# A change to a kernel

A Trainium2 kernel in raw Bass. Each change is traced through the code before it is run; then its result is given, and at the end why.

## The inputs

From the reference program:

~~~python
kernel_name = 'mk_conv_seq_d4_conv_nhwc96_r2_2deded'
~~~

The reference program's inputs, by name, type and shape:

~~~text
x: float32 [8, 64, 64, 48]
L0_conv_w_qkv: float32 [48, 144]
L0_conv_b_qkv: float32 [144]
L0_conv_w_ln: float32 [48, 48]
L0_conv_b_ln: float32 [48]
L0_conv_bn_gamma: float32 [48]
L0_conv_bn_beta: float32 [48]
L0_conv_bn_mean: float32 [48]
L0_conv_bn_var: float32 [48]
L0_conv_w1: float32 [1, 1, 96, 96]
L0_conv_b1: float32 [96]
L0_conv_w2: float32 [3, 3, 96, 96]
L0_conv_b2: float32 [96]
L0_conv_w3: float32 [1, 1, 96, 48]
L0_conv_b3: float32 [48]
L1_conv_dw_kernel: float32 [3, 3, 1, 48]
L1_conv_dw_bias: float32 [48]
L1_conv_pw_kernel: float32 [1, 1, 48, 48]
L1_conv_pw_bias: float32 [48]
L1_conv_gamma: float32 [48]
L1_conv_beta: float32 [48]
L1_conv_moving_mean: float32 [48]
L1_conv_moving_var: float32 [48]
L2_conv_Wr: float32 [48, 4]
L2_conv_br: float32 [4]
L2_conv_Wpw: float32 [4, 48, 192]
L2_conv_bpw: float32 [4, 192]
L2_conv_Wdw: float32 [4, 3, 3, 192]
L2_conv_bdw: float32 [4, 192]
L2_conv_Wpwl: float32 [4, 192, 48]
L2_conv_bpwl: float32 [4, 48]
L2_conv_g1: float32 [192]
L2_conv_b1: float32 [192]
L2_conv_m1: float32 [192]
L2_conv_v1: float32 [192]
L2_conv_g2: float32 [192]
L2_conv_b2: float32 [192]
L2_conv_m2: float32 [192]
L2_conv_v2: float32 [192]
L2_conv_g3: float32 [48]
L2_conv_b3: float32 [48]
L2_conv_m3: float32 [48]
L2_conv_v3: float32 [48]
L3_conv_dw_kernel: float32 [3, 3, 1, 48]
L3_conv_dw_bias: float32 [48]
L3_conv_pw_kernel: float32 [1, 1, 48, 48]
L3_conv_pw_bias: float32 [48]
L3_conv_gamma: float32 [48]
L3_conv_beta: float32 [48]
L3_conv_moving_mean: float32 [48]
L3_conv_moving_var: float32 [48]
~~~

## The kernel

This version passes the check below. Parts that the changes do not touch are left out, as marked.

~~~python
from contextlib import ExitStack
import concourse.bass as bass
from concourse import mybir
F32 = mybir.dt.float32
F32R = mybir.dt.float32r
ALU = mybir.AluOpType
ACT = mybir.ActivationFunctionType
AX = mybir.AxisListType
IMAGES, H, W, C = 8, 64, 64, 48
C2 = 2 * C
TOKENS = H * W
PAIRS = H // 2
HALF = TOKENS // 2
WQ = 4
RUN = W // WQ
EXPERTS = 4
M = 192
M1 = 128
M2 = M - M1
TAPS = 9
WP = W + 2
BANK = 512
CHUNKS = TOKENS // BANK
PCHUNKS = HALF // BANK
ROWS = BANK // W
Q_AT, X_AT, K_AT, TOK = 0, C, 2 * C, 3 * C + 1
SUMS = 2 * C + 1
BN_EPS = 1e-3
SLOPE = 0.2
L0, L1, L3, L2 = 0, 1, 2, 3
# ... lines 31 to 40 left out
E_BOTTOM, E_OTHER, E_ALL = M1, M1 + M2, M1 + 3 * M2
# ... lines 42 to 47 stand in the diff
        assert len(readers) % 2 == 0
        self.banks, self.readers, self.first_free = banks, readers, first_free
    def bank(self, k):
        return self.banks[k % 2]
    def take(self, pe, image, k):
        sem, each, nth = self.readers[k - 2]
        if k >= 2:
            pe.wait_ge(sem, image * each + nth)
# ... lines 56 to 60 left out
        self.sem, self.each = sem, each
    def begin(self, engine, image):
        self.engine, self.image, self.k = engine, image, 0
# ... lines 64 to 69 left out
def columns(ap, offset, dims):
    return bass.AP(ap.tensor, ap.offset + offset, [list(ap.ap[0])] + [list(d) for d in dims])
# ... lines 72 to 74 left out
def conv_chain_kernel(nc, a, out):
    ctx = ExitStack()
    with ctx:
        def sb(name, shape, dt=F32):
            return ctx.enter_context(nc.sbuf_tensor(name, shape, dt))
        def sem(name):
            return ctx.enter_context(nc.semaphore(name))
# ... lines 82 to 85 left out
        ident = sb("ident", [128, 128])
        ones = sb("ones", [128, 128])
# ... lines 88 to 101 left out
        wt_h, wt_l = ({n: sb(f"wt_{part}{n}", [128, 5, C2], F32R) for n in (L1, L3)} for part in "hl")
# ... lines 103 to 110 left out
        msum, mean, mean_b = sb("msum", [C2, PCHUNKS]), sb("mean", [C2, 1]), sb("mean_b", [C2, 128])
# ... lines 112 to 124 stand in the diff
        v = sb("v", [C2, 2, BANK])
        a_parts = {n: sb(f"a_parts{n}", [128, 2, PAIRS + 2, WP], F32R) for n in (L1, L3)}
        a_h, a_l = ({n: a_parts[n][0:C2, part, :, :] for n in (L1, L3)} for part in range(2))
        b_parts = y1_parts[:, :, 1:PAIRS + 1, :]
        x2 = [sb(f"x2_{name}", [C2, HALF], F32R) for name in ("even", "odd")]
        x2_h, x2_l = y1_h[:, PAIRS + 1:H + 1, 1:W + 1], y1_l[:, PAIRS + 1:H + 1, 1:W + 1]
        h1a = sb("h1a", [128, H + 2, WP])
        h1b = sb("h1b", [128, PAIRS + 2, WP])
        dwa = sb("dwa", [128, H, W])
# ... lines 134 to 141 stand in the diff
        def scratch(partitions, width):
            at = scratch_used[0]
# ... lines 144 to 152 left out
        norm3, norm1 = scratch(C, C), scratch(M1, M)
# ... lines 154 to 156 left out
        banks = [ctx.enter_context(nc.psum_tensor(f"bank{n}", [128, BANK], F32)) for n in range(8)]
        norm_loaded = sem("norm_loaded")
        first_loaded, w2_loaded, loaded = sem("first_loaded"), sem("w2_loaded"), sem("loaded")
# ... lines 160 to 166 stand in the diff
        xcm_ready, squared, q4_ready, root_q, root_k = (sem(n) for n in ("xcm_ready", "squared", "q4_ready", "root_q", "root_k"))
# ... lines 168 to 175 stand in the diff
        mean_ready, rwz_ready, rw_ready = (sem(n) for n in ("mean_ready", "rwz_ready", "rw_ready"))
        tap1_ready = sem("tap1_ready")
        diag_ready, taps_done = sem("diag_ready"), sem("taps_done")
        h1b_ready, h1a_ready, h2_ready = (sem(n) for n in ("h1b_ready", "h1a_ready", "h2_ready"))
        v3_ready, ah3_ready, al3_ready = (sem(n) for n in ("v3_ready", "ah3_ready", "al3_ready"))
        sync_waits = sem("sync_waits")
        outc_ready, ot_ready, stored = sem("outc_ready"), sem("ot_ready"), sem("stored")
        attn_chain, attn2_chain = Chain(sem("attn_chain"), 5), Chain(sem("attn2_chain"), 2)
        weight_chain = Chain(sem("weight_chain"), 11)
# ... lines 185 to 193 left out
        ring_b = Ring(banks[2:4], [(v_ready, PCHUNKS, n + 1) for n in range(PCHUNKS)]
                      + [(x2_ready, PCHUNKS, n + 1) for n in range(PCHUNKS)]
# ... lines 196 to 202 stand in the diff
                      + [(outc_ready, PCHUNKS, n + 1) for n in range(PCHUNKS)]
                      + [(ot_ready, 4, n + 1) for n in range(4)], first_free=True)
        UNIT_ROWS = 2 * ROWS
        OTHER_UNITS = PAIRS // UNIT_ROWS
# ... lines 207 to 214 stand in the diff
                r0 = n * UNIT_ROWS
# ... lines 216 to 268 left out
        for par in range(2):
# ... lines 270 to 285 left out
        for r0, rows, src in ((U_BPW, EXPERTS, a["L2_conv_bpw"]), (U_BDW, EXPERTS, a["L2_conv_bdw"]),
                              (U_WDW, EXPERTS * TAPS, a["L2_conv_Wdw"].rearrange("e h w m -> (e h w) m"))):
# ... lines 288 to 294 stand in the diff
        def tokens(at, outer=()):
            return columns(tok[:, :, :, :], at, [*outer, [TOK, 2 * RUN], [1, C]])
        def token(par, i, at, n):
            return tok[:, par, i, at:at + n]
# ... lines 299 to 301 left out
        marks = {}
# ... lines 303 to 309 stand in the diff
            for n, tile in enumerate(cleared_tiles):
                nc.vector.memset(tile[:], 0.0).then_inc(cleared, 1)
            steps = [0]
            def step(instruction, name=None):
                instruction.then_inc(prep_dve, 1)
                steps[0] += 1
                dve.wait_ge(prep_dve, steps[0])
                if name is not None:
                    marks[name] = steps[0]
# ... lines 319 to 361 left out
            def prepare_conv2():
# ... lines 363 to 365 left out
                step(nc.vector.tensor_tensor(w2_l[:, :, :], w2_src, w2_h[:, :, :].bitcast(F32), ALU.subtract))
                for tile, rows in ((y1_parts, H + 2), (a_parts[L1], PAIRS + 2), (a_parts[L3], PAIRS + 2)):
# ... lines 368 to 373 stand in the diff
            def prepare_norms():
                dve.wait_ge(prep_pe, 10)
                step(nc.vector.tensor_copy(col96[:, :], banks[7][0:C2, 0:T_ROWS]))
                step(nc.vector.tensor_copy(colm[:, :, :], banks[6][:, 0:2 * 64].rearrange("p (c u) -> p c u", c=2)[:, :, 0:U_ROWS]), "columns")
                step(nc.vector.tensor_scalar_add(inv96[:, L1:], col96[:, T_VAR:T_VAR + 3], BN_EPS))
                step(nc.vector.tensor_scalar_add(invm[:, :, :], colm[:, :, U_VAR:U_VAR + 2], BN_EPS), "variances")
# ... lines 380 to 440 left out
            def norms_end(image):
                attn2_chain.begin(dve, image)
                dve.wait_ge(root_q, image + 1)
                attn2_chain(nc.vector.reciprocal(r[:, 0, :], s2[:, 0, :]))
                attn2_chain(nc.vector.tensor_tensor(r[:, 0, :], r[:, 0, :], u[:, 0, :], ALU.mult))
                q = tokens(Q_AT)
                nc.vector.tensor_tensor(q, q, columns(r[:, :, :], 0, [[1, 2 * RUN], [0, C]]), ALU.mult).then_inc(q_scaled, 1)
                attn2_chain.end()
# ... lines 449 to 461 left out
            def depthwise_at(image, place, steps=slice(None)):
                if image is not None:
                    done = sum(steps_at[:place])
                    chosen = range(done, done + steps_at[place])[steps]
                    depthwise(image, chosen.start, chosen.stop)
# ... lines 467 to 496 left out
            def conv1_out(image, f):
# ... lines 498 to 502 left out
                for k in range(BEFORE, CHUNKS + 1):
                    for n in expand_beside[k] if f is not None else ():
                        if n < 4:
                            h1b_rows(f, n)
# ... lines 507 to 538 stand in the diff
                    dve.wait_ge(ah1_ready, PCHUNKS * f + m - 1)
                x_in = columns(xcm[0:C2, :], m * ROWS * WQ, [[1, ROWS * WQ], [128, RUN]])
                nc.vector.scalar_tensor_tensor(
                    out=v[:, m % 2, :].rearrange("p (a b) -> p a b", b=RUN),
                    in0=ring_b.bank(B_W3 + m)[0:C2, :].rearrange("p (a b) -> p a b", b=RUN),
                    scalar=col0[:, Z_B3:Z_B3 + 1], in1=x_in, op0=ALU.add, op1=ALU.add).then_inc(v_ready, 1)
            def l1_low_part(f, m):
                dve.wait_ge(ah1_ready, PCHUNKS * f + m + 1)
                low_part(a_h[L1], a_l[L1], v, m).then_inc(al1_ready, 1)
            def low_part(hi, lo, src, m):
                rows = slice(m * ROWS + 1, (m + 1) * ROWS + 1)
# ... lines 550 to 552 left out
            def l3_low_part(b, m):
                dve.wait_ge(v3_ready, PCHUNKS * b + m + 1)
                dve.wait_ge(ah3_ready, PCHUNKS * b + m + 1)
                low_part(a_h[L3], a_l[L3], v, m).then_inc(al3_ready, 1)
# ... lines 557 to 563 stand in the diff
                nc.vector.tensor_reduce(mean[:, :], msum[:, :], axis=AX.X, op=ALU.add).then_inc(mean_sum, 1)
                dve.wait_ge(mean_sum, f + 1)
                nc.vector.tensor_scalar(mean_b[:, :], ones[0:C2, :], mean[:, 0:1], 1.0 / TOKENS, ALU.mult, ALU.mult)\
                    .then_inc(mean_ready, 1)
            def route(f):
                dve.wait_ge(rw_done, f + 1)
                nc.vector.tensor_tensor(rwz[:, :], ring_b.bank(B_RW)[:, 0:EXPERTS], br[:, :], ALU.add).then_inc(rwz_ready, 1)
# ... lines 571 to 575 left out
            def mix_weights(f):
# ... lines 577 to 581 left out
                mix(weight_chain, wk[:, :], wpw[:, :, :])
                parts = ((slice(0, M1), slice(0, M1)), (slice(E_OTHER, E_OTHER + M2), slice(M1, M)))
# ... lines 584 to 590 stand in the diff
                    wpl[:, :, :, :].rearrange("p e c f -> p e (c f)"))
                project_weight_chain.end()
                nc.vector.tensor_copy(pc[:, 0, C:C2], pk[:, 0, :]).then_inc(pc_ready, 1)
                for half in range(2):
                    nc.vector.tensor_scalar(pc[:, 1 + half, C:C2], pk[:, 1, :], mask_half[:, half:half + 1], None, ALU.mult)\
# ... lines 596 to 625 stand in the diff
                    conv1_weights(attn)
                conv1_out(attn, f)
                if attn is None:
# ... lines 629 to 644 left out
        def wait(sp, semaphore, value):
            if not isinstance(value, int) or value > 0:
                sp.wait_ge(semaphore, value)
# ... lines 648 to 666 stand in the diff
            below, above = slice(r0 + 2, r0 + rows + 2), slice(r0, r0 + rows)
            here, behind = slice(r0, r0 + rows), slice(r0 + 1, r0 + rows + 1)
# ... lines 669 to 698 left out
        def beside_l3(sp, b, l1_images):
            for half in range(2):
                wait(sp, l1_done, PCHUNKS * l1_images - 2 + 2 * half)
                chunks = 3 + half
                wait(sp, ah3_ready, PCHUNKS * b + chunks)
                wait(sp, al3_ready, PCHUNKS * b + chunks)
                copy_beside(sp, L3, half)
        @block.sync
        def _(sp):
            for dst, src in first_loads[0:NORM_LOADS]:
                sp.dma_start(dst, src).then_inc(norm_loaded, 16)
# ... lines 710 to 724 stand in the diff
                    dst = tile[:, :, :].bitcast(F32)
                    for to, frm in ((dst[C2:128, 0:3, :], src[0:BEHIND, :, :]), (dst[0:APART, 3, :], src[BEHIND:C2, 1, :]),
# ... lines 727 to 739 stand in the diff
            iteration(0, 1, None)
            with sp.Fori(1, IMAGES - 1) as f:
# ... lines 742 to 745 left out
            sp.wait_ge(stored, 16 * WQ * IMAGES)
# ... lines 747 to 771 left out
        def _(pe):
# ... lines 773 to 786 left out
            def prepare_columns():
# ... lines 788 to 790 left out
                for half in range(2):
                    nc.tensor.matmul(banks[6][half * M2:(half + 1) * M2, 64:64 + U_ROWS], tab192[:, M1:M],
                                     ident[0:U_ROWS, 0:U_ROWS], start=True, stop=True).then_inc(prep_pe, 1)
            def prepare_biases():
                pe.wait_ge(prep_dve, marks["columns"])
                for n, (layer, t) in enumerate(((L1, T_DWB1), (L3, T_DWB3))):
                    nc.tensor.matmul(banks[7][0:C2, 64 + n:65 + n], pw[layer][0:C, :], col96[0:C, t:t + 1],
                                     start=True, stop=True).then_inc(prep_pe, 1)
# ... lines 799 to 813 stand in the diff
                    for m in range(2):
                        i = 2 * n + m
                        last = nc.tensor.matmul(bank[:, m * 2 * C2:(m + 1) * 2 * C2], xcm[:, i * 128:(i + 1) * 128],
                                                qkw[:, :], start=True, stop=True)
# ... lines 818 to 824 stand in the diff
                        first, final = par == 0 and i == 0, par == 1 and i == RUN - 1
                        last = nc.tensor.matmul(bank[0:SUMS, 0:C], token(par, i, X_AT, SUMS), token(par, i, K_AT, C),
                                                start=first, stop=final)
                last.then_inc(g_done, 1)
            def attention_weights(image):
                bank = ring_a.take(pe, image, A_M2)
                pe.wait_ge(gt_ready, 2 * image + 2)
                nc.tensor.matmul(bank[0:C, 0:C2], gt[:, :], wva_aug[:, :], start=True, stop=True)
                nc.tensor.matmul(bank[0:C, C2:C2 + 1], gm[:, :], ones[0:SUMS, 0:1], start=True, stop=True).then_inc(m2_done, 1)
# ... lines 834 to 853 left out
            def conv2(image):
                for k in range(CHUNKS):
                    bank = ring_c.take(pe, image, C_2 + k)
                    for n, (wgt, src) in enumerate(((w2_h, y1_h), (w2_l, y1_h), (w2_h, y1_l))):
                        if k == 0 and n == 0:
                            pe.wait_ge(y1h_ready, CHUNKS * image + CHUNKS)
                        if k == 0 and n == 2:
                            pe.wait_ge(y1l_ready, POOL_CHUNKS * image + POOL_CHUNKS)
                            pe.wait_ge(y1l_last, image + 1)
                        for t in range(TAPS):
# ... lines 864 to 872 stand in the diff
                rows = y2[m % 2].rearrange("p (j b w) -> p j b w", b=2, w=W)
                for par in range(2):
                    last = nc.tensor.matmul(bank[0:C2, :], w3eo[:, par, :], rows[:, :, par, :], start=par == 0, stop=par == 1)
                last.then_inc(w3_done, 1)
            def pair_conv(image, layer, ring, first, done, chunks):
                for m in chunks:
                    bank = ring.take(pe, image, first + m)
                    if m % 2 == 0:
                        pe.wait_ge(b_copied[layer][m // 2], 16 * B_COPIES * (image + 1))
                    rows = slice(m * ROWS, (m + 1) * ROWS)
                    for n, (wgt, part) in enumerate(((wt_h, 0), (wt_l, 0), (wt_h, 1))):
                        own, beside = a_parts[layer][:, part, 1:PAIRS + 1, :], b_parts[:, part, :, :]
                        for kw in range(3):
# ... lines 886 to 893 stand in the diff
                pe.wait_ge(mean_ready, image + 1)
                nc.tensor.matmul(bank[:, 0:EXPERTS], mean_b[:, :], wr[:, :], start=True, stop=True).then_inc(rw_done, 1)
# ... lines 896 to 902 stand in the diff
                bank = ring_b.take(pe, image, B_HALO)
                half = PAIRS // 2
                expand_rows(bank[:, 0:W], E_OTHER, 0, slice(half, half + 1), True, True)
                expand_rows(bank[:, W:2 * W], E_BOTTOM, 1, slice(half - 1, half), True, True).then_inc(expand_done, 1)
            def expand(image, n):
                bank = ring_b.take(pe, image, B_E + n)
                par, g = n % 2, (n if n < 4 else n - 4) // 2
# ... lines 910 to 943 left out
            def out_tokens(image):
                for n in range(4):
# ... lines 946 to 948 left out
                    for m in range(4):
                        i = 4 * n + m
                        last = nc.tensor.transpose(bank[:, m * C2:(m + 1) * C2], outc[:, i::RUN], ident[0:C2, 0:C2])
# ... lines 952 to 998 stand in the diff
# ... lines 999 to 1001 left out
            with pe.Fori(1, IMAGES - 1) as f:
                iteration(f, f + 1, f - 1)
# ... lines 1004 to 1010 stand in the diff
            act.wait_ge(prep_dve, marks["variance"])
            nc.scalar.activation(inv96[:, L0:L0 + 1], inv96[:, L0:L0 + 1], ACT.Sqrt).then_inc(prep_act, 1)
            act.wait_ge(prep_dve, marks["attention"])
            def x_out(image, chunks):
                for n in chunks:
# ... lines 1016 to 1023 stand in the diff
                        dst = columns(tok[:, :, :, :], 2 * n * TOK + at, [[TOK, 2], [RUN * TOK, 2], [1, C]])
                        nc.scalar.activation(dst, src[:, :, :, s, :], ACT.Square).then_inc(squared, 1)
            def fourth_powers(image):
                act.wait_ge(squared, 16 * image + 16)
                nc.scalar.activation(q4.rearrange("p (n c) -> p n c", c=C), tokens(Q_AT), ACT.Square).then_inc(q4_ready, 1)
            def root_of_q(image):
                act.wait_ge(norm_q, image + 1)
                nc.scalar.activation(s2[:, 0, :], s2[:, 0, :], ACT.Sqrt).then_inc(root_q, 1)
# ... lines 1032 to 1038 stand in the diff
                        if k >= 2:
                            act.wait_ge(conv1_done, CHUNKS * image + k - 1)
                        nc.scalar.activation(xq[0:C2, k % 2, :], ring_a.bank(A_XQ + k)[0:C2, :], ACT.Copy).then_inc(xq_ready, 1)
                    if image is not None and k > 0:
                        act.wait_ge(conv1_done, CHUNKS * image + k)
                        if k > Y1_BUFFERS:
# ... lines 1045 to 1056 stand in the diff
                    act.wait_ge(h1a_ready, H1A_WRITES * (image + 1))
                nc.scalar.activation(dst, tap_input(n, 0), ACT.Identity, bias=dyn[:, Y_DWB + c:Y_DWB + c + 1],
                                     scale=dyn[:, Y_DW + c * TAPS:Y_DW + c * TAPS + 1]).then_inc(tap1_ready, 1)
# ... lines 1060 to 1063 left out
            def conv2_slope(f, back):
                if back is not None:
# ... lines 1066 to 1071 stand in the diff
                                         ring_c.bank(C_2 + k)[0:C2, :], ACT.Identity, bias=b2s[:, 0:1], scale=SLOPE)\
                        .then_inc(y2_slope, 1)
                    if back is not None:
                        for n in {2: (4,), 3: (5,)}.get(k, ()):
# ... lines 1076 to 1083 stand in the diff
            def high_part(hi, src, m):
                return nc.scalar.activation(hi[:, m * ROWS + 1:(m + 1) * ROWS + 1, 1:W + 1],
                                            src[:, m % 2, :].rearrange("p (j w) -> p j w", w=W), ACT.Relu)
            def project_affine(b, l1_images, m):
                act.wait_ge(project_done, PCHUNKS * b + m + 1)
                if m < 2:
                    act.wait_ge(al1_ready, PCHUNKS * l1_images + m - 1)
                else:
                    act.wait_ge(al3_ready, PCHUNKS * b + m - 1)
                src, bias = ring_d.bank(D_P + m)[0:C2, :], dyn[0:C2, Y_B3:Y_B3 + 1]
                nc.scalar.activation(v[:, m % 2, :], src, ACT.Relu, bias=bias).then_inc(v3_ready, 1)
                nc.scalar.activation(a_h[L3][:, m * ROWS + 1:(m + 1) * ROWS + 1, 1:W + 1],
                                     src.rearrange("p (j w) -> p j w", w=W), ACT.Relu, bias=bias).then_inc(ah3_ready, 1)
            def l1_out(f, chunks):
                for m in chunks:
# ... lines 1099 to 1105 stand in the diff
                    act.wait_ge(x2_ready, PCHUNKS * f + m + 1)
                    nc.scalar.activation(x2_h[:, m * ROWS:(m + 1) * ROWS, :], x2_m.rearrange("p (j w) -> p j w", w=W), ACT.Copy)\
                        .then_inc(x2h_ready, 1)
            def route(f):
                act.wait_ge(rwz_ready, f + 1)
                nc.scalar.activation(rw[:, :], rwz[:, :], ACT.Sigmoid).then_inc(rw_ready, 1)
# ... lines 1112 to 1116 left out
            def tokens_out(b):
                for n in range(4):
# ... lines 1119 to 1121 left out
                    nc.scalar.activation(dst, src, ACT.Copy).then_inc(ot_ready, 1)
            def h1a_rows(f, n):
                par, g = n % 2, (n - 4) // 2
                r0 = 1 + 2 * ROWS * g + par
                act.wait_ge(expand_done, 13 * f + n + 2)
                nc.scalar.activation(h1a[:, r0:r0 + 2 * ROWS - 1:2, 1:W + 1],
                                     ring_b.bank(B_E + n)[:, :].rearrange("p (j w) -> p j w", w=W), ACT.Relu,
# ... lines 1129 to 1178 stand in the diff
            act.wait_ge(prep_dve, marks["pairs"])
# ... lines 1180 to 1183 left out
            act.wait_ge(h1a_ready, H1A_WRITES * IMAGES)
# ... lines 1185 to 1212 left out
~~~

## The check

Each version is built for the chip and then run in the instruction-level simulator with its race detector on. The run must end, and the outputs must be finite and agree with the reference within bounds. A version can fail by a data race, a semaphore race, a deadlock, NaN or inf, wrong values, a read of memory that it has not written, or a refusal by the build. The simulator fills memory that was never written with NaN and refuses most reads of bytes that still belong to an earlier tile.

## Change 1, to the kernel above

~~~diff
--- before.py
+++ after.py
@@ -42,6 +42,7 @@
 BEHIND = 128 - C2
 APART = C2 - BEHIND
 B_COPIES, WT_COPIES, X2_COPIES = 7, 16, 4
+X_LOADS = 3 * WQ
 Y1_BUFFERS = 3
 class Ring:
     def __init__(self, banks, readers, first_free=False):
@@ -112,13 +113,13 @@
         rwz, rw = sb("rwz", [128, EXPERTS]), sb("rw", [128, EXPERTS])
         prod, dyn = sb("prod", [128, Y_ALL, EXPERTS]), sb("dyn", [128, Y_ALL])
         wk = sb("wk", [C2, M])
-        ew_h, ew_l = sb("ew_h", [C2, E_ALL], F32R), sb("ew_l", [C, E_ALL], F32R)
+        ew_h, ew_l = (sb(n, [C2, E_ALL], F32R) for n in ("ew_h", "ew_l"))
         pk = sb("pk", [128, 2, C])
         pc = sb("pc", [128, 3, 3 * C])
         tok = sb("tok", [128, 2, RUN, TOK])
         xcm = sb("xcm", [C2 + 1, RUN * 128])
         xq = sb("xq", [C2 + 1, 2, BANK])
-        y1 = sb("y1", [C2, Y1_BUFFERS, BANK])
+        y1 = sb("y1", [128, Y1_BUFFERS, BANK])
         y1_parts = sb("y1_parts", [128, 2, H + 2, WP], F32R)
         y1_h, y1_l = (y1_parts[0:C2, part, :, :] for part in range(2))
         y2 = [t[0:C2, 0:2, :].rearrange("p a n -> p (a n)") for t in (xq, y1)]
@@ -134,8 +135,7 @@
         dwb = sb("dwb", [128, PAIRS, W])
         dwa_flat, dwb_flat = dwa[:, :, :].rearrange("p h w -> p (h w)"), dwb[:, :, :].rearrange("p h w -> p (h w)")
         outc = dwa_flat[0:C2, HALF:2 * HALF]
-        q4 = dwa_flat[:, 0:2 * RUN * C]
-        xa = q4
+        q4 = y1[:, :, :].rearrange("p a n -> p (a n)")
         ot = dwb_flat[:, 0:2 * RUN * C]
         h1a_flat = h1a[:, :, :].rearrange("p h w -> p (h w)")
         scratch_used = [0]
@@ -160,7 +160,7 @@
         wt_placed = sem("wt_placed")
         cleared, masks_ready = sem("cleared"), sem("masks_ready")
         prep_pe, prep_dve, prep_act = (sem(n) for n in ("prep_pe", "prep_dve", "prep_act"))
-        xa_loaded, x_loaded = sem("xa_loaded"), sem("x_loaded")
+        x_loaded = sem("x_loaded")
         xt_done, qk_done, g_done, m2_done, xqt_done = (sem(n) for n in ("xt_done", "qk_done", "g_done", "m2_done", "xqt_done"))
         conv1_done, conv2_done, w3_done, l1_done = (sem(n) for n in ("conv1_done", "conv2_done", "w3_done", "l1_done"))
         rw_done, expand_done, project_done, l3_done, outt_done = (sem(n) for n in ("rw_done", "expand_done", "project_done", "l3_done", "outt_done"))
@@ -168,8 +168,8 @@
         norm_q, norm_k = sem("norm_q"), sem("norm_k")
         u_ready, q_scaled, k_scaled = sem("u_ready"), sem("q_scaled"), sem("k_scaled")
         gt_ready, w1_ready = sem("gt_ready"), sem("w1_ready")
-        xq_ready, y1_slope, y1_max, y1h_ready, y1l_ready, y1l_last = (
-            sem(n) for n in ("xq_ready", "y1_slope", "y1_max", "y1h_ready", "y1l_ready", "y1l_last"))
+        xq_ready, y1_linear, y1_max, y1h_ready, y1l_ready, y1l_last = (
+            sem(n) for n in ("xq_ready", "y1_linear", "y1_max", "y1h_ready", "y1l_ready", "y1l_last"))
         y2_slope, y2_ready, v_ready, ah1_ready, al1_ready = (sem(n) for n in ("y2_slope", "y2_ready", "v_ready", "ah1_ready", "al1_ready"))
         b_copied = {n: (sem(f"b{n}_first_copied"), sem(f"b{n}_rest_copied")) for n in (L1, L3)}
         x2_ready, x2h_ready, x2l_ready, x2_copied = (sem(n) for n in ("x2_ready", "x2h_ready", "x2l_ready", "x2_copied"))
@@ -196,7 +196,7 @@
                       + [(rwz_ready, 1, 1), (h1b_ready, 6, 2)]
                       + [(h1b_ready, 6, n + 3) for n in range(4)] + [(h1a_ready, 8, n + 1) for n in range(8)])
         C_1, C_2 = 0, 8
-        ring_c = Ring(banks[4:6], [(y1_max, CHUNKS, n + 1) for n in range(CHUNKS)]
+        ring_c = Ring(banks[4:6], [(y1_linear, CHUNKS, n + 1) for n in range(CHUNKS)]
                       + [(y2_ready, CHUNKS, n + 1) for n in range(CHUNKS)])
         D_P, D_L3, D_OUT = 0, 4, 8
         ring_d = Ring(banks[6:8], [(ah3_ready, PCHUNKS, n + 1) for n in range(PCHUNKS)]
@@ -207,8 +207,8 @@
         UNITS = OTHER_UNITS + H // UNIT_ROWS
         FIRST_STEPS, PAIR_STEPS = 2 * TAPS, 2 * (TAPS - 1)
         TAP_STEPS = FIRST_STEPS + (UNITS - 2) // 2 * PAIR_STEPS
-        BY_CONV1, BY_CONV2, BY_PROJECT = 0, CHUNKS, 2 * CHUNKS
-        steps_at = (0, 1, 1, 1, 0, 1, 0, 0) + (8, 5, 5, 5, 5, 4, 4, 4) + (1, 1, 1, 3)
+        BY_CONV1, BY_CONV2, BY_L1 = 0, CHUNKS, 2 * CHUNKS
+        steps_at = (0, 1, 1, 1, 1, 1, 1, 0) + (4,) * CHUNKS + (1, 1, 2, 3, 3, 2)
         assert sum(steps_at) == TAP_STEPS
         def unit(n):
             if n < OTHER_UNITS:
@@ -288,7 +288,7 @@
             load(tab192[r0:r0 + rows, :], src)
         cleared_tiles = [w1b, tab96, w3eo]
         def y1_tokens(k):
-            return columns(y1[:, :, :], (k % Y1_BUFFERS) * BANK, [[WQ, PAIRS], [1, WQ], [128, 4]])
+            return columns(y1[0:C2, :, :], (k % Y1_BUFFERS) * BANK, [[WQ, PAIRS], [1, WQ], [128, 4]])
         def y1_view(tile, k):
             par, i0 = k // 4, 4 * (k % 4)
             return columns(tile[:, :, :], (1 + par) * WP + 1 + i0, [[2 * WP, PAIRS], [RUN, WQ], [1, 4]])
@@ -303,7 +303,7 @@
         H1B_WRITES, H1A_WRITES = 6, 8
         POOL_CHUNKS = CHUNKS - 1
         BEFORE = -1
-        expand_beside = {BEFORE: (0, 1), 0: (2,), 1: (3, 4), 7: (), 8: (10, 11), **{k: (k + 3,) for k in range(2, 7)}}
+        expand_beside = {BEFORE: (0, 1), 7: (), 8: (9, 10, 11), **{k: (k + 2,) for k in range(7)}}
         block = ctx.enter_context(nc.Block())
         @block.vector
         def _(dve):
@@ -368,6 +368,8 @@
                     edge = tile[:, :, :, :].bitcast(F32)
                     step(nc.vector.memset(edge[:, :, 0:rows:rows - 1, :], 0.0))
                     step(nc.vector.memset(edge[:, :, :, 0:WP:WP - 1], 0.0))
+                for tile in (wt_h[L1], wt_h[L3], wt_l[L1], wt_l[L3]):
+                    step(nc.vector.memset(tile[APART:128, 4, :].bitcast(F32), 0.0))
                 step(nc.vector.memset(h1b[:, 0:PAIRS + 2:PAIRS + 1, :], 0.0))
                 step(nc.vector.memset(h1b[:, :, 0:WP:WP - 1], 0.0))
                 marks["conv2"] = steps[0]
@@ -507,32 +509,28 @@
                     if k < 1 or image is None:
                         continue
                     depthwise_at(f, BY_CONV1 + k - 1)
-                    dve.wait_ge(y1_slope, CHUNKS * image + k)
-                    bank = ring_c.bank(C_1 + k - 1)
+                    dve.wait_ge(y1_linear, CHUNKS * image + k)
                     buffer = (k - 1) % Y1_BUFFERS
-                    nc.vector.tensor_tensor(y1[:, buffer, :], bank[0:C2, :], y1[:, buffer, :], ALU.max).then_inc(y1_max, 1)
-                    dve.wait_ge(y1_max, CHUNKS * image + k)
-                    nc.vector.tensor_copy(y1_view(y1_h, k - 1), y1_tokens(k - 1)).then_inc(y1h_ready, 1)
+                    nc.vector.scalar_tensor_tensor(out=y1[0:C2, buffer, :], in0=y1[0:C2, buffer, :], scalar=SLOPE,
+                                                   in1=y1[0:C2, buffer, :], op0=ALU.mult, op1=ALU.max).then_inc(y1_max, 1)
                 if image is not None:
                     dve.wait_ge(y1h_ready, CHUNKS * image + CHUNKS)
                     nc.vector.tensor_tensor(y1_view(y1_l, CHUNKS - 1), y1_tokens(CHUNKS - 1),
                                             y1_view(y1_h, CHUNKS - 1).bitcast(F32), ALU.subtract).then_inc(y1l_last, 1)
             def conv2_out(f, back):
                 for k in range(CHUNKS):
-                    low = k // 2 - 1 if k >= 3 and k % 2 == 1 else None
-                    if low is None:
+                    if k >= 2 and k % 2 == 0:
+                        depthwise_at(back, BY_CONV2 + k, steps=slice(0, 2))
+                        w3_out(f, k // 2 - 1)
+                        depthwise_at(back, BY_CONV2 + k, steps=slice(2, None))
+                        l1_low_part(f, k // 2 - 1)
+                    else:
                         depthwise_at(back, BY_CONV2 + k)
-                    else:
-                        depthwise_at(back, BY_CONV2 + k, steps=slice(0, 1))
-                        l1_low_part(f, low)
-                        depthwise_at(back, BY_CONV2 + k, steps=slice(1, None))
                     dve.wait_ge(y2_slope, CHUNKS * f + k + 1)
                     dst = y2[(k // 2) % 2][:, (k % 2) * BANK:(k % 2 + 1) * BANK]
                     nc.vector.scalar_tensor_tensor(out=dst, in0=ring_c.bank(C_2 + k)[0:C2, :],
                                                    scalar=col0[:, Z_B2:Z_B2 + 1], in1=dst,
                                                    op0=ALU.add, op1=ALU.max).then_inc(y2_ready, 1)
-                    if k >= 2 and k % 2 == 0:
-                        w3_out(f, k // 2 - 1)
             def w3_out(f, m):
                 dve.wait_ge(w3_done, PCHUNKS * f + m + 1)
                 if m >= 2:
@@ -557,7 +555,7 @@
             def x2_low_part(f, m):
                 dve.wait_ge(x2h_ready, PCHUNKS * f + m + 1)
                 rows = slice(m * ROWS, (m + 1) * ROWS)
-                nc.vector.tensor_tensor(x2_l[:, rows, :], y1[:, m % 2, :].rearrange("p (j w) -> p j w", w=W),
+                nc.vector.tensor_tensor(x2_l[:, rows, :], xq[0:C2, m % 2, :].rearrange("p (j w) -> p j w", w=W),
                                         x2_h[:, rows, :].bitcast(F32), ALU.subtract).then_inc(x2l_ready, 1)
             def mean_out(f):
                 dve.wait_ge(x2_ready, PCHUNKS * f + PCHUNKS)
@@ -584,7 +582,7 @@
                 for dst, src in parts:
                     weight_chain(nc.vector.tensor_copy(ew_h[:, dst], wk[:, src]))
                 for dst, src in parts:
-                    weight_chain(nc.vector.tensor_tensor(ew_l[:, dst], wk[0:C, src], ew_h[0:C, dst].bitcast(F32), ALU.subtract))
+                    weight_chain(nc.vector.tensor_tensor(ew_l[:, dst], wk[:, src], ew_h[:, dst].bitcast(F32), ALU.subtract))
                 weight_chain.end()
                 project_weight_chain.begin(dve, f)
                 mix(project_weight_chain, pk[:, :, :].rearrange("p c f -> p (c f)"),
@@ -596,30 +594,26 @@
                         .then_inc(pc_ready, 1)
             def iteration(f, attn, back):
                 conv2_out(f, back)
-                depthwise_at(back, BY_PROJECT)
+                depthwise_at(back, BY_L1)
+                w3_out(f, PCHUNKS - 1)
+                depthwise_at(back, BY_L1 + 1)
+                l1_low_part(f, PCHUNKS - 1)
+                if back is None:
+                    prepare_experts()
+                for m in range(3):
+                    depthwise_at(back, BY_L1 + 2 + m)
+                    x2_low_part(f, m)
+                mean_out(f)
+                x2_low_part(f, 3)
+                depthwise_at(back, BY_L1 + 5)
+                if attn is not None:
+                    norms_begin(attn)
+                route(f)
                 if back is not None:
                     l3_low_part(back, 0)
-                depthwise_at(back, BY_PROJECT + 1)
-                w3_out(f, PCHUNKS - 1)
-                depthwise_at(back, BY_PROJECT + 2)
-                l1_low_part(f, PCHUNKS - 1)
-                if back is not None:
-                    l3_low_part(back, 1)
-                    depthwise_at(back, BY_PROJECT + 3)
-                else:
-                    prepare_experts()
-                x2_low_part(f, 0)
-                x2_low_part(f, 1)
-                if back is not None:
-                    l3_low_part(back, 2)
-                    l3_low_part(back, 3)
-                x2_low_part(f, 2)
-                mean_out(f)
-                x2_low_part(f, 3)
-                route(f)
-                if attn is not None:
-                    norms_begin(attn)
                 mix_weights(f)
+                for m in range(1, PCHUNKS) if back is not None else ():
+                    l3_low_part(back, m)
                 if attn is not None:
                     norms_end(attn)
                     sums_out(attn)
@@ -648,19 +642,14 @@
                 sp.sem_inc(sync_waits, 1)
         def x_rows(image):
             return a["x"][image].rearrange("(j b) (q i) c -> b q j i c", b=2, q=WQ)
-        def load_xa(sp, image, projected):
-            src = x_rows(image)
-            wait(sp, project_done, projected)
-            by_column = xa.rearrange("p (i b c) -> p b i c", b=2, c=C)
-            for n in range(2 * WQ):
-                par, q = n % 2, n // 2
-                sp.dma_start(by_column[q::WQ, par], src[par, q]).then_inc(xa_loaded, 16)
         def load_x(sp, image):
             src = x_rows(image)
             wait(sp, xqt_done, CHUNKS * image)
             for n in range(2 * WQ):
                 par, q = n % 2, n // 2
                 sp.dma_start(tok[q::WQ, par, :, X_AT:X_AT + C], src[par, q]).then_inc(x_loaded, 16)
+            for q in range(WQ):
+                sp.dma_start(tok[q::WQ, 1, :, Q_AT:Q_AT + C], src[0, q]).then_inc(x_loaded, 16)
         def copy_beside(sp, n, half):
             r0, rows = half * PAIRS // 2, PAIRS // 2
             rest = C - BEHIND
@@ -710,15 +699,11 @@
             sp.wait_ge(cleared, len(cleared_tiles))
             for dst, src in first_loads[NORM_LOADS:]:
                 sp.dma_start(dst, src).then_inc(first_loaded, 16)
-            load_xa(sp, 0, 0)
             load_x(sp, 0)
             sp.dma_start(w2_f.rearrange("p (t o) -> p t o", t=TAPS), a["L0_conv_w2"].rearrange("h w i o -> i (h w) o"))\
                 .then_inc(w2_loaded, 16)
             for dst, src in loads:
                 sp.dma_start(dst, src).then_inc(loaded, 16)
-            sp.wait_ge(xt_done, 4)
-            sp.wait_ge(norm_q, 1)
-            load_xa(sp, 1, 0)
             sp.wait_ge(prep_dve, marks["pairs"])
             for n in (L1, L3):
                 for src, tile in zip(wt_beside[n], (wt_h[n], wt_l[n])):
@@ -727,13 +712,11 @@
                                     (dst[APART:128, 3, :], src[BEHIND:C2, 0, :]), (dst[0:APART, 4, :], src[BEHIND:C2, 2, :])):
                         sp.dma_start(to, frm).then_inc(wt_placed, 16)
             def iteration(f, attn, back):
+                if attn is not None:
+                    load_x(sp, attn)
                 beside_l1(sp, f)
-                if attn is not None and back is not None:
-                    load_xa(sp, attn, PCHUNKS * (f - 1) + 2)
                 if back is not None:
                     beside_l3(sp, back, f + 1)
-                if attn is not None:
-                    load_x(sp, attn)
                 copy_x2(sp, f)
                 if back is not None:
                     store(sp, back)
@@ -799,15 +782,15 @@
             def transpose_x(image, chunks):
                 for n in chunks:
                     if n == 0:
-                        pe.wait_ge(xa_loaded, 32 * WQ * (image + 1))
+                        pe.wait_ge(x_loaded, 16 * X_LOADS * (image + 1))
                     bank = ring_a.take(pe, image, A_XT + n)
                     for m in range(4):
                         i = 4 * n + m
                         last = nc.tensor.transpose(bank[0:C2, m * 128:(m + 1) * 128],
-                                                   xa[:, i * C2:(i + 1) * C2], ident[:, :])
+                                                   token(1, i, Q_AT, C2), ident[:, :])
                     last.then_inc(xt_done, 1)
-            def attention_scores(image):
-                for n in range(8):
+            def attention_scores(image, banks_of_two):
+                for n in banks_of_two:
                     bank = ring_a.take(pe, image, A_QK + n)
                     if n % 2 == 0:
                         pe.wait_ge(xcm_ready, 4 * image + n // 2 + 1)
@@ -818,7 +801,6 @@
                     last.then_inc(qk_done, 1)
             def attention_sums(image):
                 bank = ring_a.take(pe, image, A_G)
-                pe.wait_ge(x_loaded, 32 * WQ * (image + 1))
                 pe.wait_ge(k_scaled, image + 1)
                 for par in range(2):
                     for i in range(RUN):
@@ -864,9 +846,9 @@
                             rows, cols = slice(k * ROWS + t // 3, k * ROWS + t // 3 + ROWS), slice(t % 3, t % 3 + W)
                             last = nc.tensor.matmul(bank[0:C2, :], wgt[:, t, :], src[:, rows, cols],
                                                     start=t + n == 0, stop=t == TAPS - 1 and n == 2)
+                        if n == 0 and k >= 2 and k % 2 == 0:
+                            w3(image, k // 2 - 1)
                     last.then_inc(conv2_done, 1)
-                    if k >= 2 and k % 2 == 0:
-                        w3(image, k // 2 - 1)
             def w3(image, m):
                 bank = ring_b.take(pe, image, B_W3 + m)
                 pe.wait_ge(y2_ready, CHUNKS * image + 2 * m + 2)
@@ -886,8 +868,7 @@
                             nc.tensor.matmul(bank[0:C2, :], wgt[layer][:, kw, :], own[:, rows, kw:kw + W],
                                              start=n + kw == 0, stop=False)
                         nc.tensor.matmul(bank[0:C2, :], wgt[layer][:, 3, :], beside[:, rows, 1:W + 1], start=False, stop=False)
-                        last = nc.tensor.matmul(bank[0:C2, :], wgt[layer][0:APART, 4, :], beside[0:APART, rows, 2:W + 2],
-                                                start=False, stop=n == 2)
+                        last = nc.tensor.matmul(bank[0:C2, :], wgt[layer][:, 4, :], beside[:, rows, 2:W + 2], start=False, stop=n == 2)
                     last.then_inc(done, 1)
             def routing(image):
                 bank = ring_b.take(pe, image, B_RW)
@@ -896,7 +877,7 @@
             def expand_rows(out_ap, at, par, rows, start, stop):
                 src = x2[par][:, rows.start * W:rows.stop * W]
                 nc.tensor.matmul(out_ap, ew_h[:, at:at + M1], src, start=start, stop=False)
-                return nc.tensor.matmul(out_ap, ew_l[:, at:at + M1], src[0:C, :], start=False, stop=stop)
+                return nc.tensor.matmul(out_ap, ew_l[:, at:at + M1], src, start=False, stop=stop)
             def expand_halo(image):
                 pe.wait_ge(weight_chain.sem, weight_chain.each * (image + 1))
                 pe.wait_ge(x2_copied, 16 * X2_COPIES * (image + 1))
@@ -952,47 +933,51 @@
                     last.then_inc(outt_done, 1)
             def l1(image, chunks):
                 pair_conv(image, L1, ring_b, B_L1, l1_done, chunks)
-            def l3(image):
-                pair_conv(image, L3, ring_d, D_L3, l3_done, range(PCHUNKS))
+            def l3(image, chunks):
+                pair_conv(image, L3, ring_d, D_L3, l3_done, chunks)
+            def prepare_norms():
+                pe.wait_ge(prep_dve, marks["pairs"])
+                pe.wait_ge(wt_placed, 16 * WT_COPIES)
+                nc.tensor.matmul(banks[7][:, 128:128 + C], ones[0:C, :], norm3[:, :], start=True, stop=True).then_inc(prep_pe, 1)
+                for n in range(2):
+                    rows, cols = slice(0, (M1, M2)[n]), slice(n * M1, (M1, M)[n])
+                    nc.tensor.matmul(banks[7][0:C2, 192 + cols.start:192 + cols.stop], ones[rows, 0:C2], norm1[rows, cols],
+                                     start=True, stop=True).then_inc(prep_pe, 1)
             def iteration(f, attn, back):
                 conv2(f)
+                if attn is not None:
+                    transpose_x(attn, (0, 1))
+                w3(f, PCHUNKS - 1)
+                if back is None:
+                    prepare_norms()
+                l1(f, (0,))
+                if attn is not None:
+                    transpose_x(attn, (2, 3))
+                l1(f, (1,))
+                if attn is not None:
+                    attention_scores(attn, range(4))
+                l1(f, (2,))
+                if attn is not None:
+                    attention_scores(attn, range(4, 8))
+                l1(f, (3,))
                 if back is not None:
                     project(back, (0,))
-                w3(f, PCHUNKS - 1)
-                if back is not None:
-                    project(back, (1,))
-                else:
-                    pe.wait_ge(prep_dve, marks["pairs"])
-                    pe.wait_ge(wt_placed, 16 * WT_COPIES)
-                    nc.tensor.matmul(banks[7][:, 128:128 + C], ones[0:C, :], norm3[:, :], start=True, stop=True).then_inc(prep_pe, 1)
-                    for n in range(2):
-                        rows, cols = slice(0, (M1, M2)[n]), slice(n * M1, (M1, M)[n])
-                        nc.tensor.matmul(banks[7][0:C2, 192 + cols.start:192 + cols.stop], ones[rows, 0:C2], norm1[rows, cols],
-                                         start=True, stop=True).then_inc(prep_pe, 1)
-                l1(f, (0, 1))
-                if back is not None:
-                    project(back, (2, 3))
-                if attn is not None:
-                    transpose_x(attn, (0, 1))
-                l1(f, (2,))
-                if attn is not None:
-                    transpose_x(attn, (2, 3))
-                l1(f, (3,))
-                if attn is not None:
-                    attention_scores(attn)
                 routing(f)
                 if back is not None:
-                    l3(back)
+                    project(back, (1, 2, 3))
                 if attn is not None:
                     attention_sums(attn)
                 if back is not None:
+                    l3(back, (0, 1))
+                if attn is not None:
+                    attention_weights(attn)
+                if back is not None:
+                    l3(back, (2, 3))
                     out_tokens(back)
-                if attn is not None:
-                    attention_weights(attn)
                 expand_halo(f)
                 conv1(attn, f)
             transpose_x(0, range(4))
-            attention_scores(0)
+            attention_scores(0, range(8))
             attention_sums(0)
             attention_weights(0)
             conv1(0, None)
@@ -1004,7 +989,7 @@
             iteration(IMAGES - 1, None, IMAGES - 2)
             last_taps(IMAGES - 1)
             project(IMAGES - 1, range(PCHUNKS), last_image=True)
-            l3(IMAGES - 1)
+            l3(IMAGES - 1, range(PCHUNKS))
             out_tokens(IMAGES - 1)
         @block.scalar
         def _(act):
@@ -1016,8 +1001,8 @@
                     act.wait_ge(xt_done, 4 * image + n + 1)
                     nc.scalar.activation(xcm[0:C2, n * BANK:(n + 1) * BANK], ring_a.bank(A_XT + n)[0:C2, :], ACT.Copy)\
                         .then_inc(xcm_ready, 1)
-            def scores_out(image):
-                for n in range(8):
+            def scores_out(image, banks_of_two):
+                for n in banks_of_two:
                     act.wait_ge(qk_done, 8 * image + n + 1)
                     src = ring_a.bank(A_QK + n)[:, 0:4 * C2].rearrange("p (m b s c) -> p m b s c", m=2, b=2, s=2)
                     for s, at in enumerate((Q_AT, K_AT)):
@@ -1032,7 +1017,7 @@
             def root_of_k(image):
                 act.wait_ge(norm_k, image + 1)
                 nc.scalar.activation(rk[:, :], rk[:, :], ACT.Sqrt, scale=float(TOKENS)).then_inc(root_k, 1)
-            def conv1_slope(image, f):
+            def conv1_high(image, f):
                 for k in range(BEFORE, CHUNKS + 1):
                     if image is not None and 0 <= k < CHUNKS:
                         act.wait_ge(xqt_done, CHUNKS * image + k + 1)
@@ -1045,12 +1030,20 @@
                             act.wait_ge(y1l_ready, POOL_CHUNKS * image + k - Y1_BUFFERS)
                         else:
                             after(act, y1l_last, image)
-                        nc.scalar.activation(y1[:, (k - 1) % Y1_BUFFERS, :], ring_c.bank(C_1 + k - 1)[0:C2, :], ACT.Copy, scale=SLOPE)\
-                            .then_inc(y1_slope, 1)
-                    if f is not None:
-                        for n in expand_beside[k]:
-                            if n >= 4:
-                                h1a_rows(f, n)
+                        nc.scalar.activation(y1[0:C2, (k - 1) % Y1_BUFFERS, :], ring_c.bank(C_1 + k - 1)[0:C2, :], ACT.Copy)\
+                            .then_inc(y1_linear, 1)
+                    if image is not None and k > 1:
+                        y1_high_part(image, k - 2)
+                    for i, n in enumerate(expand_beside[k] if f is not None else ()):
+                        if n >= 4:
+                            h1a_rows(f, n)
+                        if k == CHUNKS and i == 0 and image is not None:
+                            y1_high_part(image, CHUNKS - 1)
+                if f is None:
+                    y1_high_part(image, CHUNKS - 1)
+            def y1_high_part(image, k):
+                act.wait_ge(y1_max, CHUNKS * image + k + 1)
+                nc.scalar.activation(y1_view(y1_h, k), y1_tokens(k), ACT.Copy).then_inc(y1h_ready, 1)
             def first_tap(image, n):
                 _, dst, c, _ = unit(n)
                 if n == PE_UNITS[0]:
@@ -1066,6 +1059,8 @@
                     first_tap(back, 2)
                     first_tap(back, 3)
                 for k in range(CHUNKS):
+                    if k >= 2 and k % 2 == 0:
+                        l1_high_part(f, k // 2 - 1)
                     act.wait_ge(conv2_done, CHUNKS * f + k + 1)
                     after(act, w3_done, PCHUNKS * f + k // 2 - 1)
                     nc.scalar.activation(y2[(k // 2) % 2][:, (k % 2) * BANK:(k % 2 + 1) * BANK],
@@ -1076,8 +1071,6 @@
                             first_tap(back, n)
                         for n in finished_at(BY_CONV2 + k):
                             finish_unit(back, n)
-                    if k >= 2 and k % 2 == 0:
-                        l1_high_part(f, k // 2 - 1)
             def l1_high_part(f, m):
                 act.wait_ge(v_ready, PCHUNKS * f + m + 1)
                 high_part(a_h[L1], v, m).then_inc(ah1_ready, 1)
@@ -1099,7 +1092,7 @@
                     act.wait_ge(l1_done, PCHUNKS * f + m + 1)
                     if m >= 2:
                         act.wait_ge(x2l_ready, PCHUNKS * f + m - 1)
-                    x2_m = y1[:, m % 2, :]
+                    x2_m = xq[0:C2, m % 2, :]
                     nc.scalar.activation(x2_m, ring_b.bank(B_L1 + m)[0:C2, :], ACT.Identity,
                                          bias=conv_bias[:, 0:1], scale=inv96[:, L1:L1 + 1],
                                          accum_out=msum[:, m:m + 1]).then_inc(x2_ready, 1)
@@ -1129,50 +1122,48 @@
                                      bias=dyn[:, Y_B1:Y_B1 + 1]).then_inc(h1a_ready, 1)
             def iteration(f, attn, back):
                 conv2_slope(f, back)
+                l1_high_part(f, PCHUNKS - 1)
+                if attn is not None:
+                    x_out(attn, (0, 1))
+                l1_out(f, (0,))
+                if attn is not None:
+                    x_out(attn, (2, 3))
+                l1_out(f, (1,))
+                if attn is not None:
+                    scores_out(attn, range(4))
+                l1_out(f, (2,))
+                if attn is not None:
+                    scores_out(attn, range(4, 8))
+                l1_out(f, (3,))
+                if attn is not None:
+                    fourth_powers(attn)
                 if back is not None:
                     project_affine(back, f + 1, 0)
-                l1_high_part(f, PCHUNKS - 1)
-                if back is not None:
-                    project_affine(back, f + 1, 1)
-                l1_out(f, (0,))
-                if back is not None:
                     finish_unit(back, 4)
                     finish_unit(back, 5)
-                l1_out(f, (1,))
-                if back is not None:
-                    project_affine(back, f + 1, 2)
-                    project_affine(back, f + 1, 3)
-                if attn is not None:
-                    x_out(attn, (0, 1))
-                l1_out(f, (2,))
-                if attn is not None:
-                    x_out(attn, (2, 3))
-                l1_out(f, (3,))
-                if attn is not None:
-                    scores_out(attn)
                 route(f)
-                if attn is not None:
-                    fourth_powers(attn)
+                for m in range(1, PCHUNKS) if back is not None else ():
+                    project_affine(back, f + 1, m)
+                if attn is not None:
+                    root_of_q(attn)
                 if back is not None:
                     l3_out(back, (0, 1))
                 if attn is not None:
-                    root_of_q(attn)
+                    root_of_k(attn)
                 if back is not None:
                     l3_out(back, (2, 3))
                     tokens_out(back)
-                if attn is not None:
-                    root_of_k(attn)
                 act.wait_ge(weight_chain.sem, weight_chain.each * (f + 1))
                 for t in range(TAPS) if attn is None else ():
                     nc.scalar.activation(tap_diag[:, t * 128:(t + 1) * 128], ident[:, :], ACT.Copy,
                                          scale=dyn[:, Y_DW + t:Y_DW + t + 1]).then_inc(diag_ready, 1)
-                conv1_slope(attn, f)
+                conv1_high(attn, f)
             x_out(0, range(4))
-            scores_out(0)
+            scores_out(0, range(8))
             fourth_powers(0)
             root_of_q(0)
             root_of_k(0)
-            conv1_slope(0, None)
+            conv1_high(0, None)
             act.wait_ge(prep_dve, marks["variances"])
             nc.scalar.activation(inv96[:, L1:], inv96[:, L1:], ACT.Sqrt).then_inc(prep_act, 1)
             nc.scalar.activation(invm[:, :, :], invm[:, :, :], ACT.Sqrt).then_inc(prep_act, 1)
~~~

### Trace

1. The hunks, in order.
- `X_LOADS = 12` counts the DMAs of one `load_x`.
- `ew_l` grows to 96 partitions. `y1` becomes 128 partitions.
- `q4` moves from `dwa` to `y1`, and `xa` and `xa_loaded` go.
- `y1_slope` becomes `y1_linear`, which is also ring_c's reader for C_1.
- `steps_at` and the `BY_L1` places are redrawn, and so is `expand_beside`.
- `wt_h`/`wt_l` rows 64:128 of slot 4 are memset.
- DVE: y1 maximum in place, `w3_out`/`l1_low_part` moved within conv2, x2 read from `xq`, full-height `ew_l`, new order in `iteration`.
- SP: `load_x` also writes tok's Q columns of parity 1 and runs first in the iteration.
- PE: transposes read tok, w3 sits inside conv2, L1/L3 slot 4 uses 128 rows, expand uses 96 rows, the iteration is reordered.
- ACT: linear copy, `y1_high_part`, x2 staged in `xq`, the iteration is reordered.

2. Does `token(1, i, Q_AT, C2)` hold what `xa` held? Columns 0:48 are loaded from `src[0, q]` and 48:96 from `src[1, q]`, which is the old (b, c) order. Twelve DMAs raise `x_loaded` by 192, and PE waits 16·12·(image+1). The wait removed from `attention_sums` is covered, since PE has already waited in `transpose_x`. ACT's squares overwrite Q columns of run i only after `qk_done`, which follows transposes of those runs on PE. The next `load_x` waits for all eight `xqt_done` of the prior image. This closes.

3. Is `q4` in `y1` safe? 3·512 = 1536 = 2·16·48, so the shape fits. ACT writes it after `l1_out(f, (3,))`, whose `l1_done` follows w3(3), the last reader of `y2[1]`. The next y1 write is in `conv1_high`, behind `root_of_q`'s wait on `norm_q`. The old code used that same `norm_q` as its release for reloading `xa` over `q4`. The lines of `norms_begin` are left out.

4. Is x2 in `xq` safe? `l1_out(0)` waits `l1_done`, after every w3 read of `y2[0]`. For m=2 ACT waits `x2l_ready` 4f+1, so buffer 0 has been read. `conv1_high` rewrites `xq` after the `weight_chain` wait, and on DVE that chain follows `x2_low_part(f, 3)`. The Trainium skill's PSUM page calls the VectorE queue strict FIFO. This closes.

5. The y1 pipeline: for k=4, ACT writes buffer 0 after `y1l_ready` 7·image+1, so chunk 0 is free; at k=8 buffer 1 needs chunk 4, count 5 = 8−3. `y1_high_part` covers chunks 0 to 6 at k=2..8, and chunk 7 after `h1a_rows(f, 9)`, or after the loop when f is None. Eight `y1h_ready` result. This closes.

6. `steps_at` sums to 6+32+12 = 50 = 18+2·16. Steps 18 and 34 fall at conv2 k=2 and k=6. There ACT calls `l1_high_part` before any finish, and DVE's `l1_low_part` needs exactly that call. w3(0) inside chunk k=2 needs `y2_ready` 2, from chunks 0 and 1. No cycle appears.

7. `expand_beside[8] = (9, 10, 11)`: expand 11 needs `h1a_rows` 9, which ACT reaches after `conv1_done` 8. This is safe if PE issues conv1 chunk 7 before expand 11. PE's loop is left out, so this stays open.

8. Slot 4 at 128 rows: weight rows 64:128 are zeroed in F32 bitcast. Data columns 1:65 were already read through slot 3, and column 65 is zeroed by the edge memset on all partitions. Zero times finite follows. The placing DMAs touch only rows 0:64 of slot 4. For `ew_l`, the padding columns 128:192 and 256:320 have their clearing left out.

9. `xcm`: w3_out(3) reads it for image f, while ACT's `x_out(attn, (0, 1))` overwrites it. ACT first runs `l1_high_part(f, 3)`, waiting `v_ready` 4f+4, which w3_out(3) raises. This closes.

10. Now the iteration order around `mix_weights`. The old DVE ran `l3_low_part(back, 0..3)`, then `route(f)`, then `mix_weights(f)`. Each low part waits `v3_ready`, so all four `project_affine(back, …)` writes of v were complete before the new image's weights. The new DVE runs `route(f)`, `l3_low_part(back, 0)`, `mix_weights(f)`, and only then low parts 1 to 3.

11. What does image `back` still read at that point? ACT now runs `route(f)` and then `project_affine(back, f + 1, m)` for m=1..3, with `bias = dyn[0:C2, Y_B3:Y_B3 + 1]`. PE runs routing and then `project(back, (1, 2, 3))`, the project convolution. The tile `pc` belongs to its weights, being filled in `mix_weights` after `project_weight_chain`. Both `dyn` and `pc` are single tiles with no image index.

12. Who overwrites them? `pc[:, 0, C:C2]` and `pc[:, 1 + half, C:C2]` are visibly written by DVE at the end of `mix_weights(f)`, just after `project_weight_chain.end()`. The exact `dyn` write is left out. ACT waits `weight_chain` for f and then reads `dyn[:, Y_DW + t…]` and, in `h1a_rows(f, …)`, `dyn[:, Y_B1…]` as image f's values, so that update belongs with the same stage. Project's own operand lines are left out too.

13. Trip f=1, back=0. ACT raises `rw_ready` in `route(1)`. DVE can then go through `mix_weights(1)` after low part 0, which needs only `v3_ready` 1. Meanwhile ACT's affine 1 waits `project_done` 2 and `al1_ready` 8, and affine 2 waits `project_done` 3 and `al3_ready` 1. Those printed waits hold neither read before DVE's rewrite, nor do any hold the rewrite for them. PE's projects 2 and 3 wait ring_d on `ah3_ready` 1 and 2, which do not hold DVE either.

14. Affine 3 is sharper: it waits `al3_ready` 4·back+2, raised by `l3_low_part(0, 1)`, which DVE runs after all of `mix_weights(1)`. If Y_B3 is renewed with the rest of `dyn`, chunk 3 of image 0 always takes image 1's bias.

15. Could a left-out wait at the head of `mix_weights` save it? A wait for all four affines would close a cycle: affine 3 needs low part 1, which sits behind `mix_weights`. A wait for `project_done` 4·f would protect `pc` and still leave the `dyn` reads of affines 2 and 3. The old order needed no wait here, because low part 3 stood in front. So the ordering that protected both tiles was removed and nothing printed replaces it.

16. Forecast: the x loads, `q4`, x2 and `xcm` moves hold. The main fault expected is DVE's rewrite of the routed weights and biases for image f while ACT and PE still use image f−1's. It is met in the first looped iteration and is unordered, so the race detector should report it before outputs are compared. Stale-image bias values would come second, a hang through an unseen wait third.

Verdict before the run: it fails with a data race (chance of passing: 9 in 100).

### Result

The version failed with a data race.

~~~text
RaceCondition: Single-core race (core 0)
WRITE(dyn) without proper synchronization with prior op READ(dyn) which is Activation instruction #184, but this WRITE is only synchronized with Activation instructions through #180.
Prior Instruction I-4318 : ACT Activation out=[dt.float32r@a_parts2_set+1123:[[4488, 96], [66, 8], [1, 64]]] in=[dt.float32@bank6_set:[[512, 96], [1, 512]], dt.float32@dyn_set+22:[[23, 96], [1, 1]], 1, 0] func=ActivationFunctionType.Relu  update:S[ah3_ready]++1
Current Instruction I-792 : DVE TensorReduce wait:S[weight_chain]>=R[DVE_tmp_789] out=[dt.float32@dyn_set:[[23, 128], [1, 23]]] in=[dt.float32@prod_set:[[92, 128], [4, 23], [1, 4]]] op=AluOpType.add axis=AxisListType.X  update:S[weight_chain]++1
~~~

## Trying a fix

Steps 10 to 13 found it. #184 writes `a_parts2` from row 17 with `dyn` column 22, so it is affine 2; #180 is the Sigmoid of `route`. Low part 3 must again precede `mix_weights(f)`: it covers every affine, and through `project_done` every project.

~~~diff
--- before.py
+++ after.py
@@ -612,7 +612,7 @@
                 if back is not None:
                     l3_low_part(back, 0)
-                mix_weights(f)
                 for m in range(1, PCHUNKS) if back is not None else ():
                     l3_low_part(back, m)
+                mix_weights(f)
                 if attn is not None:
                     norms_end(attn)
~~~

DVE's wait for the fourth `v3_ready` of `back` now precedes the write of `dyn` and `pc`. No cycle shows: ACT's affines need only `route(f)`, the projects and earlier low parts, and PE's projects stand before `attention_sums` and `expand_halo`. No count changes. The remaining risk is a second fault hidden by the first, likely in conv1 and its expand order, where PE's loop is left out. Chance of passing: 80 in 100.

The patched version passed the check.

The run confirms that with `mix_weights(f)` behind low part 3 no race, hang or wrong value remains in the simulator; the patched version was not run on a chip. It cures the fault and keeps the rest of the change, giving up only the place of `mix_weights(f)` before low parts 1 to 3; all of these run in order on DVE. The race shown was on `dyn`, so that `pc` too needed the cover is not proven alone. A second `dyn` and `pc`, used by alternate images, might be another mend; it was not tried.

## Why change 1 failed

A single tile may be rewritten for the next image only after the last read for the old one, and the Trainium skill's overview page says engines synchronise only through semaphores. Before the change, low part 3 in front of `mix_weights` supplied that order.

A chip would be harmed: affine 3 waits for a count that low part 1 raises after `mix_weights`, so it reads the next image's bias (not run).

The trace in hindsight. The forecast was right, by the right cause. Steps 10 to 14 decided it. The message settles the left-out write of `dyn` and step 15's doubt: no unseen wait covers the read. Step 13 is false in one detail that changes nothing: low part 0 needs not "only `v3_ready` 1" but also `ah3_ready` 1, which affine 0 raises as well. Step 3's `norms_begin`, step 7's conv1 loop, step 8's `ew_l` clearing and the `pc` half of step 11 rested on left-out lines. Step 14's "If" is settled by the TensorReduce over all 23 columns of `dyn`, the bias column among them. Step 3's remark on the old code holds for the first reload only: before `load_xa(sp, 1, 0)` SP waited for `norm_q`, but in the loop `load_xa` waited for `project_done`. This does not touch the verdict.

To carry over. When reordering loops that overlap two images, list the single-buffered tiles the next image rewrites and check that the rewriting engine has waited, directly or through a chain of waits, for the last old-image reader, not just the first of its chunks.
